# A change to a kernel

A Trainium2 kernel in raw Bass. Each change is traced through the code before it is run; then its result is given, and at the end why.

## The inputs

From the reference program:

~~~python
kernel_name = 'mk_prb_d2_jaxref_r8_069a81'
~~~

The reference program's inputs, by name, type and shape:

~~~text
L0_attn_x: float32 [1, 2048, 128]
L0_attn_Wq: float32 [128, 128]
L0_attn_Wk: float32 [128, 128]
L0_attn_Wv: float32 [128, 128]
L0_attn_Wo: float32 [128, 128]
L0_attn_bo: float32 [128]
L0_ffn_Wqkv: float32 [6, 128, 3072]
L0_ffn_q_scale: float32 [6, 64]
L0_ffn_k_scale: float32 [6, 64]
L0_ffn_Wo: float32 [6, 1024, 128]
L0_ffn_ln_g: float32 [6, 128]
L0_ffn_ln_b: float32 [6, 128]
L0_ffn_W1: float32 [6, 128, 682]
L0_ffn_b1: float32 [6, 682]
L0_ffn_W2: float32 [6, 341, 128]
L0_ffn_b2: float32 [6, 128]
L1_attn_theta_log: float32 [64]
L1_attn_nu_log: float32 [64]
L1_attn_gamma_log: float32 [64]
L1_attn_B_re: float32 [64, 128]
L1_attn_B_im: float32 [64, 128]
L1_attn_C_re: float32 [128, 64]
L1_attn_C_im: float32 [128, 64]
L1_attn_D: float32 [128]
L1_ffn_fast_b: float32 [16, 16]
L1_ffn_w_fc: float32 [512, 128]
L1_ffn_w_proj: float32 [128, 512]
L1_ffn_u: float32 [512, 16]
L1_ffn_v: float32 [16, 128]
L1_ffn_gate: float32 []
~~~

## The kernel

This version passes the check below. Parts that the changes do not touch are left out, as marked.

~~~python
from contextlib import ExitStack
import concourse.bass as bass
import numpy as np
from concourse import mybir
F32 = mybir.dt.float32
BF16 = mybir.dt.bfloat16
F32R = mybir.dt.float32r
I32 = mybir.dt.int32
HI_BITS = -4096
ALU = mybir.AluOpType
ACT = mybir.ActivationFunctionType
AX = mybir.AxisListType
P = 128
T = 2048
D = 128
NT = T // P
NG = 4
# ... lines 18 to 22 left out
WIN = 32
INNER = HEADS * DH
FF = int(D * 4 * 2 / 3)
# ... lines 26 to 29 left out
UNITS = NT * UT
BODY = 8
WCH = 2 * INNER // BANK
LAG = 5
# ... lines 34 to 39 stand in the diff
def program(nc, a, out):
    ctx = ExitStack()
    with ctx:
        def sb(name, shape, dt=F32):
            return ctx.enter_context(nc.sbuf_tensor(name, shape, dt))
        def sem(name):
            return ctx.enter_context(nc.semaphore(name))
        PS = ctx.enter_context(nc.psum_tensor("PS", [P, 8, BANK], F32))
# ... lines 48 to 51 left out
        ident = sb("ident", [P, P])
# ... lines 53 to 55 left out
        loaded_x = sem("loaded_x")
        loaded_const = sem("loaded_const")
        const_ready = sem("const_ready")
        ident_ready = sem("ident_ready")
        a_w = sb("a_w", [P, 4 * D])
        a_bo = sb("a_bo", [P, 1])
        a_maskf = sb("a_maskf", [P, 2, 2 * P])
# ... lines 63 to 68 stand in the diff
        l_fb = sb("l_fb", [16, 16])
        l_ut = sb("l_ut", [16, 512])
        l_v = sb("l_v", [16, D])
        loaded_a = sem("loaded_a")
        loaded_l = sem("loaded_l")
        wqkv = sb("wqkv", [P, 3 * INNER])
        wo = sb("wo", [P, HEADS // 2, D])
        w1 = sb("w1", [P, 2 * FF])
        w2 = sb("w2", [P, len(FCH), D])
# ... lines 78 to 83 left out
        loaded_tab, loaded_qkv, loaded_wo, loaded_mlp = (sem(n) for n in
                                                        ("loaded_tab", "loaded_qkv", "loaded_wo", "loaded_mlp"))
        w_hi = sb("w_hi", [P, 2 * INNER], F32R)
        w_lo = sb("w_lo", [P, 2 * INNER], F32R)
        w_cut = [sb(f"w_cut{i}", [P, BANK], I32) for i in range(2)]
        w_cut_ready, w_hi_ready, w_lo_ready = (sem(n) for n in ("w_cut_ready", "w_hi_ready", "w_lo_ready"))
        w = dict(PS=PS, XT=XT, XN=XN, X0=X0, X1=X1, ident=ident, ident_bf=ident_bf, mean_w=mean_w, eps_c=eps_c,
# ... lines 91 to 97 stand in the diff
        stage_norm_input(nc, a, w)
        stage_mixed_attention(nc, a, w)
        stage_layers(nc, a, w)
        stage_last_layer(nc, a, w, out)
def stage_norm_input(nc, a, m):
    PS, XT, XN, X0, X1 = m["PS"], m["XT"], m["XN"], m["X0"], m["X1"]
    with ExitStack() as ctx:
        def sb(name, shape, dt=F32):
            return ctx.enter_context(nc.sbuf_tensor(name, shape, dt))
        def sem(name):
            return ctx.enter_context(nc.semaphore(name))
        xin = sb("xin", [P, NT, D])
        sqr = sb("sqr", [P, T])
        turned = sem("turned")
        xt_ready = sem("xt_ready")
        mean_done = sem("mean_done")
        centred = sem("centred")
        squared = sem("squared")
        var_done = sem("var_done")
        logged = sem("logged")
        rstd_ready = sem("rstd_ready")
        xn_ready = sem("xn_ready")
        x0_set = sem("x0_set")
        x0_shifted = sem("x0_shifted")
        block = ctx.enter_context(nc.Block())
        @block.sync
        def _(sp):
            sp.dma_start(m["ident"][:, :], a["c_ident"]).then_inc(m["loaded_const"], 16)
# ... lines 126 to 137 left out
            sp.dma_start(flat(m["wo"][:, :, :]), a["l_wo"][0, :, :]).then_inc(m["loaded_wo"], 16)
            sp.dma_start(m["w1"][:, :], a["L0_ffn_W1"][0, :, :]).then_inc(m["loaded_mlp"], 16)
            sp.dma_start(flat(m["w2"][:, :, :]), a["l_w2"][0, :, :]).then_inc(m["loaded_mlp"], 16)
            sp.dma_start(m["par"][:, :], a["l_par"][0, :, :]).then_inc(m["loaded_mlp"], 16)
            for t, n in ((m["l_vec"], "l_vec"), (m["l_gate"], "l_gate"), (m["l_b"], "l_b"), (m["l_ct"], "l_ct"),
                         (m["l_fb"], "L1_ffn_fast_b"), (m["l_ut"], "l_ut"), (m["l_v"], "L1_ffn_v")):
                sp.dma_start(t[:, :], a[n]).then_inc(m["loaded_l"], 16)
            sp.dma_start(m["l_w"][:, :, :], a["l_w"]).then_inc(m["loaded_l"], 16)
        @block.gpsimd
        def _(pool):
            pool.memset(m["mean_w"][:, :], 1.0 / D).then_inc(m["const_ready"], 1)
# ... lines 149 to 168 left out
        def _(act):
            for g in range(NG):
                act.wait_ge(turned, 4 * g + 4)
                act.activation(XT[:, g * GT:(g + 1) * GT], PS[:, g, :], ACT.Copy).then_inc(xt_ready, 1)
# ... lines 173 to 176 left out
            def upper_w(c):
                act.wait_ge(m["w_cut_ready"], c + 1)
                act.activation(m["w_hi"][:, c * BANK:(c + 1) * BANK], m["w_cut"][c % 2][:, :].bitcast(F32), ACT.Copy)\
                   .then_inc(m["w_hi_ready"], 1)
# ... lines 181 to 184 left out
            act.activation(sqr[:, :], flat(PS[:, 0:4, :]), ACT.Ln, bias=m["eps_c"][:, 0:1]).then_inc(logged, 1)
            act.wait_ge(logged, 1)
            for h in range(2):
                half = sqr[:, h * T // 2:(h + 1) * T // 2]
                act.activation(half, half, ACT.Exp, scale=-0.5).then_inc(rstd_ready, 1)
            upper_w(2)
            upper_w(3)
            for g in range(NG):
                act.wait_ge(xn_ready, g + 1)
                act.activation(X0[64:128, PAD + 1 + g * GT:PAD + 1 + (g + 1) * GT],
                               XN[64:128, g * GT:(g + 1) * GT], ACT.Copy).then_inc(x0_shifted, 1)
        @block.vector
        def _(dve):
            dve.wait_ge(m["loaded_const"], 16)
            dve.tensor_copy(m["ident_bf"][:, :], m["ident"][:, :]).then_inc(m["ident_ready"], 1)
            for g in range(NG):
                dve.wait_ge(mean_done, g + 1)
                dve.tensor_tensor(XN[:, g * GT:(g + 1) * GT], XT[:, g * GT:(g + 1) * GT], PS[:, 4 + g, :],
                                  ALU.subtract).then_inc(centred, 1)
            def layernorm():
                dve.wait_ge(m["const_ready"], 4)
                for g in range(NG):
                    cols = slice(g * GT, (g + 1) * GT)
                    dve.wait_ge(rstd_ready, 1 + g // 2)
                    dve.tensor_tensor(XN[:, cols], XN[:, cols], sqr[:, cols], ALU.mult).then_inc(xn_ready, 1)
# ... lines 210 to 214 left out
            for c in range(WCH):
                w = m["wqkv"][:, c * BANK:(c + 1) * BANK]
                cut = m["w_cut"][c % 2]
                if c >= 2:
                    dve.wait_ge(m["w_hi_ready"], c - 1)
                dve.tensor_scalar(cut[:, :], w.bitcast(I32), HI_BITS, None, ALU.bitwise_and)\
                   .then_inc(m["w_cut_ready"], 1)
                dve.wait_ge(m["w_cut_ready"], c + 1)
                dve.tensor_tensor(m["w_lo"][:, c * BANK:(c + 1) * BANK], w, cut[:, :].bitcast(F32), ALU.subtract)\
                   .then_inc(m["w_lo_ready"], 1)
            layernorm()
def stage_mixed_attention(nc, a, m):
    PS, XT, XN, maskf, bmask = m["PS"], m["XT"], m["XN"], m["a_maskf"], m["a_bmask"]
    LH, E = 4, 8
# ... lines 229 to 233 left out
    PB = PS[0:LW, 1, :]
    SCO = PS[:, 2:4, :].rearrange("p b n -> p (b n)").rearrange("p (h n) -> p h n", h=LH)
    PTB = PS[:, 4:6, :].rearrange("p b n -> p (b n)")
# ... lines 237 to 239 left out
    OL = PS[:, 6, 2 * P + GW:2 * P + GW + LH * (E + 1)].rearrange("p (h e) -> p h e", h=LH)
    CX = PS[0:GW, 7, 0:GW + 1]
    with ExitStack() as ctx:
        def sb(name, shape, dt=F32):
            return ctx.enter_context(nc.sbuf_tensor(name, shape, dt))
        def sem(name):
            return ctx.enter_context(nc.semaphore(name))
# ... lines 247 to 303 left out
        def _(pe):
            def slot(b, k, on_):
                if on_(0):
# ... lines 307 to 311 left out
                    for h in range(LH):
                        last = pe.matmul(PB[:, h * P:(h + 1) * P], wq_z[:, h, :], x, start=True, stop=True)
                    last.then_inc(S["pe_proj"], 1)
                if on_(2):
# ... lines 316 to 318 left out
                    for h in range(LH):
                        for c in range(2):
                            last = pe.transpose(PTB[:, (2 * h + c) * P:(2 * h + c + 1) * P],
# ... lines 322 to 334 left out
                def scores(hs):
# ... lines 336 to 340 left out
                    for h in hs:
                        for c in range(2):
                            last = pe.matmul(SCO[:, h, c * P:(c + 1) * P], qz[j % 2][:, h, :],
# ... lines 344 to 369 left out
                if on_(2):
# ... lines 371 to 373 left out
                    for h in range(LH):
                        for c in range(2):
                            last = pe.matmul(OL[:, h, :], pt[:, (2 * h + c) * P:(2 * h + c + 1) * P],
# ... lines 377 to 438 left out
        def _(dve):
            def heads(x, n=GH):
                return x.rearrange("p (h e) -> p h e", h=n)
            def slot(b, k, on_):
# ... lines 443 to 448 left out
                def context(j, i):
# ... lines 450 to 456 left out
                    dve.reciprocal(cr[:, :], cd[:, :]).then_inc(S["dve_cra"], 1)
                    dve.wait_ge(S["dve_cra"], nb)
                    dve.scalar_tensor_tensor(out=cn[(i + 1) % 2][:, :], in0=cx[:, 0:GW], scalar=cr[:, 0:1],
                                             in1=bmask[:, :], op0=ALU.mult, op1=ALU.mult).then_inc(S["dve_cn"], 1)
                if on_(1):
# ... lines 462 to 465 left out
                    dve.tensor_reduce(mx[:, :], SCO, AX.X, ALU.max).then_inc(S["dve_mx"], 1)
                    dve.wait_ge(S["dve_mx"], n)
                    dve.wait_ge(S["act_ex"], n - 1)
                    dve.tensor_tensor(sm[:, :, :], SCO, mx[:, :].unsqueeze(2).to_broadcast([P, LH, 2 * P]),
                                      ALU.subtract).then_inc(S["dve_sm"], 1)
                if on_(0):
# ... lines 472 to 474 left out
                    dve.tensor_reduce(qs[i][:, :], heads(qe[i][:, :]), AX.X, ALU.add).then_inc(S["dve_qs"], 1)
                    dve.wait_ge(S["dve_qs"], n)
                    dve.wait_ge(S["pool_qf"], n - 2)
                    dve.reciprocal(qi[i][:, :], qs[i][:, :]).then_inc(S["dve_qi"], 1)
# ... lines 479 to 481 left out
                    dve.scalar_tensor_tensor(out=kf[i][:, :], in0=ke[i][:, :], scalar=1.0, in1=kp[i][:, :],
                                             op0=ALU.min, op1=ALU.add).then_inc(S["dve_kf"], 1)
# ... lines 484 to 487 left out
                if on_(1):
# ... lines 489 to 491 left out
                    dve.tensor_copy(oc[j % 4][:, LW:D], OG).then_inc(S["dve_og"], 1)
                if on_(2):
                    j = k - 2
                    n = n_(b, j)
                    dve.reciprocal(oi[:, :], OL[:, :, E]).then_inc(S["dve_oi"], 1)
# ... lines 497 to 500 left out
                if on_(3):
                    j = k - 3
                    cols = bass.ds(b * (TB * P) + j * P, P)
                    dve.scalar_tensor_tensor(out=XT[:, cols], in0=CT, scalar=m["a_bo"][:, 0:1], in1=XT[:, cols],
                                             op0=ALU.add, op1=ALU.add).then_inc(S["dve_xt"], 1)
# ... lines 506 to 516 left out
        def _(pool):
            def heads(x):
                return x.rearrange("p (h e) -> p h e", h=GH)
            def slot(b, k, on_):
                n = n_(b, k)
                i = k % 2
                if on_(0):
                    pool.wait_ge(S["pe_proj"], n - 2)
                    pool.tensor_tensor(xs[i][:, :], XN[:, bass.ds(b * (TB * P) + k * P, P)],
                                       ones[:, 0:1].to_broadcast([P, P]), ALU.mult).then_inc(S["pool_xs"], 1)
# ... lines 527 to 550 left out
            for v in vl:
                last = pool.memset(v[:, :, :], 1.0)
            last.then_inc(zeroed, 1)
            pool.wait_ge(zeroed, 1)
            pool.wait_ge(m["loaded_a"], 64)
            for h in range(LH):
                last = pool.tensor_copy(wq_z[:, h, h * E:(h + 1) * E], m["a_w"][:, h * E:(h + 1) * E])
            last.then_inc(zeroed, 1)
            pool.wait_ge(zeroed, 2)
            tiles(pool, slot)
def stage_layers(nc, a, m):
    PS, X0, X1 = m["PS"], m["X0"], m["X1"]
# ... lines 563 to 567 left out
    w_cut_ready, w_hi_ready, w_lo_ready = m["w_cut_ready"], m["w_hi_ready"], m["w_lo_ready"]
    QK = [PS[:, 0, :], PS[:, 1, :]]
    VB = PS[:, 2, :]
    TR = PS[:, 3, :]
    PO = PS[:, 4, :]
    SO = PS[:, 5:7, :]
    SC, OC, OE = 0, 2 * 2 * WIN, DH + 1
    AC = PS[:, 7, 0:P]
# ... lines 576 to 578 left out
    with ExitStack() as ctx:
        def sb(name, shape, dt=F32):
            return ctx.enter_context(nc.sbuf_tensor(name, shape, dt))
        def sem(name):
            return ctx.enter_context(nc.semaphore(name))
# ... lines 584 to 607 left out
        on = [sb(f"on{i}", [P, 2, 2, DH]) for i in range(2)]
        xc = sb("xc", [P, T])
        sqt = sb("sqt", [P, P])
        ve = sb("ve", [P, 1])
# ... lines 612 to 617 stand in the diff
            "sq_ready", "v_ready", "qkt_ready", "po_ready", "p_ready",
            "ss_ready", "qn_ready", "cm_ready", "qr_ready", "ri_ready", "on_ready", "mx_ready", "sm_ready",
            "kp_ready", "sg_ready", "rn_ready", "rs_ready")}
        S = unit_sems
        x_cut_ready, x_hi_ready, x_lo_ready = (sem(n) for n in ("x_cut_ready", "x_hi_ready", "x_lo_ready"))
        x_staged, tab_ready, lay_ready, x1_ready = (sem(n) for n in ("x_staged", "tab_ready", "lay_ready", "x1_ready"))
        mean_done, centred, squared, var_done, var_ready, rstd_ready, spread, scaled, xn_ready = (
            sem(n) for n in ("f_mean_done", "f_centred", "f_squared", "f_var_done", "f_var_ready", "f_rstd_ready",
                             "f_spread", "f_scaled", "f_xn_ready"))
        ha_done, hg_done, gl_ready, h_ready, mo_done, x0_ready = (
            sem(n) for n in ("ha_done", "hg_done", "gl_ready", "h_ready", "mo_done", "x0_ready"))
# ... lines 629 to 639 left out
        def layer_slots(eng, slot, l, after=None):
# ... lines 641 to 654 left out
        def _(sp):
# ... lines 656 to 658 left out
            def load_wo(l):
                sp.dma_start(flat(wo[:, :, :]), a["l_wo"][bass.ds(l, 1), :, :].rearrange("o p n -> p (o n)"))\
# ... lines 661 to 676 left out
        def _(pe):
# ... lines 678 to 684 left out
            def slot(l, b, k, on_):
# ... lines 686 to 698 left out
                def values(windows):
# ... lines 700 to 702 left out
                    for w in windows:
                        for h in range(2):
                            last = pe.matmul(VB[64 * h:64 * h + 64, w * P:(w + 1) * P],
# ... lines 706 to 711 left out
                if on_(3) or on_(4):
                    pe.wait_ge(S["po_ready"], n_po(l, b, k) - 1)
                    last = None
                    if on_(3):
                        j = k - 3
                        pe.wait_ge(S["p_ready"], n_unit(l, b, j))
                        for p in range(2):
                            last = pe.transpose(PO[:, p * P:(p + 1) * P], pr[j % 2][:, p, :], m["ident"][:, :])
                    if on_(4):
                        j = k - 4
                        pe.wait_ge(S["on_ready"], n_unit(l, b, j))
                        for p in range(2):
                            last = pe.transpose(PO[:, (2 + p) * P:(3 + p) * P],
                                                on[j % 2][:, p, :, :].rearrange("p a b -> p (a b)"), m["ident"][:, :])
                    last.then_inc(S["po_done"], 1)
                if on_(5):
# ... lines 728 to 732 left out
                    for p in range(2):
                        last = pe.matmul(AC, wo[:, 2 * g + p, :], po[(k - 1) % 2][:, (2 + p) * P:(3 + p) * P],
                                         start=(g == 0 and p == 0), stop=(g == UT - 1 and p == 1))
                    last.then_inc(S["wo_done"], 1)
                if on_(2):
# ... lines 738 to 740 left out
                    for p in range(4):
                        last = pe.transpose(TR[:, p * P:(p + 1) * P], qr[j % 2][:, p * P:(p + 1) * P], m["ident"][:, :])
                    last.then_inc(S["tr_done"], 1)
# ... lines 744 to 767 left out
                if on_(3):
                    j = k - 3
                    for p in range(2):
                        for w in range(4):
                            for h in range(2):
                                rows = slice(64 * h, 64 * h + 64)
                                last = pe.matmul(SO[WIN * w:WIN * w + WIN, h, OC + p * OE:OC + (p + 1) * OE],
# ... lines 775 to 782 left out
                if on_(2):
                    j = k - 2
                    g = j % UT
                    for p in range(2):
                        for w in range(4):
                            for h in range(2):
                                rows = slice(64 * h, 64 * h + 64)
                                last = pe.matmul(SO[WIN * w:WIN * w + WIN, h, SC + p * 64:SC + (p + 1) * 64],
# ... lines 791 to 804 left out
            def outp(l, g):
# ... lines 806 to 810 left out
                for c, (o, n) in enumerate(FCH):
                    last = pe.matmul(PS[:, 6 + g % 2, :], w2[0:n, c, :], hb[g % 2][c][0:n, :],
# ... lines 813 to 864 left out
        def _(act):
# ... lines 866 to 908 left out
            def upper_w(l, c):
                act.wait_ge(w_cut_ready, l * WCH + (c + 1))
                act.wait_ge(S["qk_done"], n_unit(l, 0, -1))
                act.activation(w_hi[:, c * BANK:(c + 1) * BANK], w_cut[c % 2][:, :].bitcast(F32), ACT.Copy)\
                   .then_inc(w_hi_ready, 1)
# ... lines 914 to 943 left out
        def _(dve):
# ... lines 945 to 954 left out
            def halve_x(l, b, t):
# ... lines 956 to 962 left out
                dve.tensor_tensor(x_lo[t % 2][:, :], x, x_cut[:, :].bitcast(F32), ALU.subtract).then_inc(x_lo_ready, 1)
            def halve_w(l, c):
# ... lines 965 to 967 left out
                dve.wait_ge(w_hi_ready, n - 2)
                dve.tensor_scalar(w_cut[c % 2][:, :], w.bitcast(I32), HI_BITS, None, ALU.bitwise_and)\
                   .then_inc(w_cut_ready, 1)
                dve.wait_ge(w_cut_ready, n)
                dve.wait_ge(S["qk_done"], n_unit(l, 0, -1))
                dve.tensor_tensor(w_lo[:, c * BANK:(c + 1) * BANK], w, w_cut[c % 2][:, :].bitcast(F32), ALU.subtract)\
                   .then_inc(w_lo_ready, 1)
            def centre(mu, n, c0):
                dve.wait_ge(mean_done, n)
                static = isinstance(c0, int)
                dve.tensor_tensor(xc[:, slice(c0, c0 + P) if static else bass.ds(c0, P)],
                                  X1[:, slice(PAD + c0, PAD + c0 + P) if static else bass.ds(c0 + PAD, P)],
                                  mu, ALU.subtract).then_inc(centred, 1)
            def variance(va, n):
                dve.wait_ge(var_done, n)
                dve.wait_ge(rstd_ready, n - 1)
                dve.tensor_scalar(ve[:, :], va, LN_EPS, None, ALU.add).then_inc(var_ready, 1)
            def scale(rb, n, cols):
                dve.wait_ge(spread, n)
                dve.wait_ge(squared, n)
                dve.tensor_tensor(xc[:, cols], xc[:, cols], rb, ALU.mult).then_inc(scaled, 1)
# ... lines 989 to 993 left out
            def slot(l, b, k, on_):
                sc = SO[:, :, SC:SC + P].rearrange("p h (r e) -> p h r e", r=2)
                o = SO[:, :, OC:OC + 2 * OE].rearrange("p h (r e) -> p h r e", e=OE)
                if on_(3):
                    j = k - 3
                    dve.wait_ge(S["s_done"], n_unit(l, b, j))
                    dve.tensor_reduce(mx[j % 2][:, :, :], sc, AX.X, ALU.max).then_inc(S["mx_ready"], 1)
                if on_(4):
                    j = k - 4
                    dve.wait_ge(S["pv_done"], n_unit(l, b, j))
                    dve.reciprocal(ri[j % 2][:, :, :], o[:, :, :, DH]).then_inc(S["ri_ready"], 1)
# ... lines 1005 to 1017 left out
                if on_(4):
# ... lines 1019 to 1021 left out
                    dve.tensor_tensor(on[j % 2][:, :, :, :].rearrange("p r h e -> p h r e"), o[:, :, :, 0:DH],
                                      ri[j % 2][:, :, :].unsqueeze(3).to_broadcast([P, 2, 2, DH]), ALU.mult)\
                       .then_inc(S["on_ready"], 1)
                if on_(2):
# ... lines 1026 to 1030 left out
                    dve.tensor_tensor(qr[j % 2][:, :], cm[j % 2][:, :], rs[j % 2][:, :], ALU.add)\
                       .then_inc(S["qr_ready"], 1)
                if on_(1):
# ... lines 1034 to 1038 left out
                    dve.tensor_tensor(heads(qn[i][:, :]), heads(QK[i]),
                                      rn[i][:, :].unsqueeze(2).to_broadcast([P, 8, DH]), ALU.mult)\
# ... lines 1041 to 1044 left out
                    for s in range(2):
                        last = dve.tensor_tensor(
                            heads(cm[i][:, 256 * s:256 * s + 256]), heads(qn[i][:, 256 * s:256 * s + 256]),
                            tab[(j // UT) % 2][:, 2 * s, :].unsqueeze(1).to_broadcast([P, 4, DH]), ALU.mult)
                    last.then_inc(S["cm_ready"], 1)
                if on_(0):
                    n = n_unit(l, b, k)
                    dve.wait_ge(S["sq_ready"], n)
                    dve.tensor_reduce(ss[k % 2][:, :], heads(sq[k % 2][:, :]), AX.X, ALU.add)\
# ... lines 1054 to 1062 left out
                if on_(5) and k % UT == 0:
                    j = k - 5
                    dve.wait_ge(S["wo_done"], n_unit(l, b, j))
                    t0 = b * (2 * P) + (j // UT) * P + PAD
                    for h in range(2):
# ... lines 1068 to 1073 stand in the diff
                for g in range(NG):
                    for c, (o, n) in enumerate(FCH):
                        i = 3 * g + c
                        dve.wait_ge(ha_done, l * (NG * 3) + (i + 1))
# ... lines 1078 to 1080 left out
                        dve.scalar_tensor_tensor(out=hb[g % 2][c][0:n, :], in0=PS[0:n, 2 * c, :],
                                                 scalar=par[0:n, 3 + c:3 + c + 1], in1=gl[i % 2][0:n, :],
                                                 op0=ALU.add, op1=ALU.mult).then_inc(h_ready, 1)
                        if i == 0:
                            variance(VA_E, last_tile)
                        if i == 2:
                            cols = slice((NT - 1) * P, NT * P)
                            scale(RB_E, last_tile, cols)
# ... lines 1089 to 1094 stand in the diff
                            halve_x(l + 1, 0, 0)
                if more:
                    first_slot(slot, l + 1)
                residual(l, NG - 1)
            def residual(l, g):
                dve.wait_ge(mo_done, l * NG + (g + 1))
                for h in range(2):
                    r = slice(64 * h, 64 * h + 64)
                    c0 = PAD + h + g * GT
                    dve.scalar_tensor_tensor(out=X0[r, c0:c0 + GT], in0=PS[r, 6 + g % 2, :], scalar=par[r, 2:3],
                                             in1=X1[r, c0:c0 + GT], op0=ALU.add, op1=ALU.add)\
                       .then_inc(x0_ready, 1)
            def layer(l, more):
                layer_slots(dve, slot, l)
                dve.wait_ge(loaded_mlp, l * 48 + 48)
                mlp(l, more)
# ... lines 1111 to 1116 left out
        def _(pool):
# ... lines 1118 to 1121 left out
            for q in qkt:
                last = pool.memset(q[:, 2:4, P:P + WIN], 0.0)
            last.then_inc(lay_ready, 1)
            pool.wait_ge(lay_ready, 1)
            pool.wait_ge(ready, 3)
            def stage(l, b, t):
                if not (isinstance(b, int) and b == 0 and t < 2):
                    pool.wait_ge(S["v_done"], n_unit(l, b, (t - 1) * UT - 1))
                pool.tensor_tensor(xs[t % 2][:, :], X0[:, bass.ds(b * (2 * P) + t * P, WIN + P)],
                                   ones[:, 0:1].to_broadcast([P, WIN + P]), ALU.mult).then_inc(x_staged, 1)
            def table(l, b, t):
                if not (isinstance(b, int) and b == 0 and t < 2):
                    pool.wait_ge(S["cm_ready"], n_unit(l, b, (t - 1) * UT - 1))
                pool.tensor_tensor(
                    tab[t % 2][:, :, :].rearrange("p (s c) e -> p s (c e)", s=2),
                    lay4[:, :].rearrange("p (s n) -> p s n", s=2),
                    rot[:, bass.ds(b * 2 + t, 1), :].to_broadcast([P, 2, 2 * DH]), ALU.mult).then_inc(tab_ready, 1)
# ... lines 1139 to 1142 left out
            def slot(l, b, k, on_):
                if k % UT == 3 and on_(8):
                    deviation(n_ln(l, b, k))
                if on_(1):
# ... lines 1147 to 1152 left out
                    for s in range(2):
                        for h in range(2):
# ... lines 1155 to 1157 left out
                            last = pool.tensor_tensor(
                                part(rs[i], h), part(qn[i], 1 - h),
                                tab[(j // UT) % 2][:, 2 * s + 1, 32 * h:32 * h + 32].unsqueeze(1)
                                .to_broadcast([P, 4, 32]), ALU.mult)
                    last.then_inc(S["rs_ready"], 1)
                if on_(0):
# ... lines 1164 to 1168 left out
                    pool.tensor_tensor(qkt[g][:, 2:4, 0:WIN], qkt[g][:, 2:4, P:P + WIN],
                                       kshift[:, 0:1].unsqueeze(2).to_broadcast([P, 2, WIN]), ALU.mult)\
# ... lines 1171 to 1178 left out
            def start(l, first):
# ... lines 1180 to 1182 left out
                pool.tensor_tensor(lay4[:, :], xpos[:, :], qks[:, bass.ds(l, 1), :].rearrange("p o n -> p (o n)"),
                                   ALU.mult).then_inc(lay_ready, 1)
# ... lines 1185 to 1188 left out
            def layer(l, more):
# ... lines 1190 to 1192 left out
                if more:
                    start(l + 1, False)
            start(0, True)
# ... lines 1196 to 1211 stand in the diff
            return ctx.enter_context(nc.sbuf_tensor(name, shape, dt))
        def sem(name):
            return ctx.enter_context(nc.semaphore(name))
        sqr = sb("l_sqr", [P, T])
# ... lines 1216 to 1228 stand in the diff
        ang = sb("l_ang", [P, 2])
        rev = sb("l_rev", [P, 2])
        sc2 = sb("l_sc2", [P, 2])
        ab = sb("l_ab", [P, 2])
        bs = sb("l_bs", [P, D])
        bt = sb("l_bt", [P, D])
        cs = sb("l_cs", [P, D])
# ... lines 1236 to 1239 left out
        yo = sb("l_yo", [P, NT, D])
        x1_set, v_step, a_step, p_step = sem("l_x1_set"), sem("l_v_step"), sem("l_a_step"), sem("l_p_step")
        mean_done, centred, squared, var_done, logged, rstd_ready, xn_ready = (
# ... lines 1243 to 1250 stand in the diff
        h_done, relu_ready, rr_ready, y_done, yd_ready, yt_ready, back_done, yo_ready, stored = (
            sem("l_" + n) for n in ("h_done", "relu_ready", "rr_ready", "y_done", "yd_ready", "yt_ready",
                                    "back_done", "yo_ready", "stored"))
# ... lines 1254 to 1259 left out
        def hidden_after(n):
            return range(n, n + 1) if n < NG * FC else range(0)
# ... lines 1262 to 1266 left out
                             yo[:, 4 * g:4 * g + 4, :]).then_inc(stored, 16)
            sp.wait_ge(stored, 16 * NG)
        @block.tensor
# ... lines 1270 to 1280 stand in the diff
                  .then_inc(var_done, 1)
                if g == 1:
# ... lines 1283 to 1293 stand in the diff
                pe.matmul(PS[:, 4 + g, :], bt[:, :], XN[:, g * GT:(g + 1) * GT], start=True, stop=True)\
                  .then_inc(bu_done, 1)
            pe.wait_ge(wlr_ready, 1)
            def hidden(i):
                g, c = i // FC, i % FC
                if i >= 2:
                    pe.wait_ge(relu_ready, i - 1)
                pe.matmul(PS[:, 6 + i % 2, :], wtt[:, c, :], XN[:, g * GT:(g + 1) * GT], start=True, stop=True)\
# ... lines 1302 to 1306 left out
            for n, (s, g) in enumerate(scan):
# ... lines 1308 to 1327 left out
            for g in range(NG):
                cols = slice(g * GT, (g + 1) * GT)
                pe.matmul(PS[:, g, :], cs[:, :], hs[:, cols], start=True, stop=False)
                pe.wait_ge(rr_ready, FC * (g + 1))
                for c in range(FC):
                    last = pe.matmul(PS[:, g, :], wtt[:, FC + c, :], rr[:, c, cols], start=False, stop=(c == FC - 1))
                last.then_inc(y_done, 1)
            for g in range(NG):
                pe.wait_ge(yt_ready, g + 1)
                for n in range(4 * g, 4 * g + 4):
                    last = pe.transpose(PS[:, 4 + g, (n % 4) * P:(n % 4 + 1) * P], yt[:, n * P:(n + 1) * P],
                                        m["ident"][:, :])
                last.then_inc(back_done, 1)
# ... lines 1341 to 1354 stand in the diff
                   .then_inc(squared, 1)
            act.wait_ge(bt_done, 1)
            act.activation(bt[:, :], PS[:, 0, 0:P], ACT.Copy).then_inc(a_step, 1)
            act.wait_ge(var_done, NG)
            act.activation(sqr[:, :], flat(PS[:, 4:8, :]), ACT.Ln, bias=m["eps_c"][:, 0:1]).then_inc(logged, 1)
            act.wait_ge(logged, 1)
# ... lines 1361 to 1369 stand in the diff
            for n, (s, g) in enumerate(scan):
                if g == NG - 1 and s < STEPS - 1:
                    act.wait_ge(pow_done, s + 1)
                    act.activation(la[:, s + 1, :], PS[:, 5, 0:2 * P], ACT.Copy).then_inc(pow_ready, 1)
                for i in hidden_after(n):
                    act.wait_ge(h_done, i + 1)
                    act.activation(rr[:, i % FC, i // FC * GT:(i // FC + 1) * GT], PS[:, 6 + i % 2, :], ACT.Relu)\
                       .then_inc(relu_ready, 1)
            for g in range(NG):
                act.wait_ge(back_done, g + 1)
                act.activation(yo[:, 4 * g:4 * g + 4, :].rearrange("p n d -> p (n d)"), PS[:, 4 + g, :], ACT.Copy)\
                   .then_inc(yo_ready, 1)
        @block.gpsimd
        def _(pool):
            for i in range(NG * FC):
                g, c = i // FC, i % FC
                r = rr[:, c, g * GT:(g + 1) * GT]
                pool.wait_ge(relu_ready, i + 1)
                pool.tensor_tensor(r, r, r, ALU.mult).then_inc(rr_ready, 1)
        @block.vector
        def _(dve):
            for g in range(NG):
                for h in range(2):
                    r = slice(64 * h, 64 * h + 64)
# ... lines 1394 to 1399 stand in the diff
                ins.then_inc(v_step, 1)
                dve.wait_ge(v_step, step[0])
            dve.wait_ge(lam_exp, 2)
            chain(dve.tensor_scalar(ang[:, 0:1], ex[:, 1:2], 1.0 / TWO_PI, None, ALU.mult))
            chain(dve.tensor_scalar(ang[:, 1:2], ex[:, 1:2], 1.0 / TWO_PI, 0.25, ALU.mult, ALU.add))
            chain(dve.tensor_scalar(ang[:, :], ang[:, :], ROUND, ROUND, ALU.add, ALU.subtract))
            for i in range(2):
                chain(dve.scalar_tensor_tensor(out=rev[:, i:i + 1], in0=ang[:, i:i + 1], scalar=-TP_HI,
                                               in1=ex[:, 1:2], op0=ALU.mult, op1=ALU.add))
            chain(dve.scalar_tensor_tensor(out=rev[:, :], in0=ang[:, :], scalar=-TP_LO, in1=rev[:, :],
                                           op0=ALU.mult, op1=ALU.add))
            chain(dve.tensor_scalar(rev[:, 1:2], rev[:, 1:2], float(np.pi / 2), None, ALU.add))
            dve.tensor_scalar(rev[:, :], rev[:, :], PI_F, -PI_F, ALU.min, ALU.max).then_inc(lam_sin, 1)
            for g in range(NG):
                cols = slice(g * GT, (g + 1) * GT)
                dve.wait_ge(mean_done, g + 1)
                dve.tensor_tensor(XN[:, cols], XT[:, cols], PS[:, g, :], ALU.subtract).then_inc(centred, 1)
            dve.tensor_scalar(bs[:, :], m["l_b"][:, :], ex[:, 2:3], None, ALU.mult).then_inc(bt_ready, 1)
            dve.wait_ge(lam_exp, 3)
            chain(dve.tensor_scalar(ab[:, 0:1], sc2[:, 1:2], ex[:, 3:4], None, ALU.mult))
            chain(dve.tensor_scalar(ab[:, 1:2], sc2[:, 0:1], ex[:, 3:4], m["l_vec"][:, 3:4], ALU.mult, ALU.mult))
            for h in range(2):
                chain(dve.tensor_scalar(sj[:, 64 * h:64 * h + 64], m["ident"][:, 64 - 64 * h:128 - 64 * h], ab[:, 1:2],
                                        None, ALU.mult))
            dve.scalar_tensor_tensor(out=la[:, 0, 0:P], in0=m["ident"][:, :], scalar=ab[:, 0:1], in1=sj[:, :],
                                     op0=ALU.mult, op1=ALU.add).then_inc(lam_set, 1)
# ... lines 1426 to 1454 stand in the diff
                if s == 0:
                    dve.wait_ge(bu_ready, NG)
                dve.wait_ge(sh_done, n + 1)
                dve.tensor_tensor(hs[:, cols], PS[:, n % 4, 0:(g + 1) * GT - lo], hs[:, cols], ALU.add)\
                   .then_inc(hs_ready, 1)
            for g in range(NG):
                cols = slice(g * GT, (g + 1) * GT)
                dve.wait_ge(y_done, g + 1)
                dve.scalar_tensor_tensor(out=tmp[g % 2][:, :], in0=XN[:, cols], scalar=m["l_vec"][:, 4:5],
                                         in1=PS[:, g, :], op0=ALU.mult, op1=ALU.add).then_inc(yd_ready, 1)
                dve.wait_ge(yd_ready, g + 1)
                dve.tensor_tensor(yt[:, cols], XT[:, cols], tmp[g % 2][:, :], ALU.add).then_inc(yt_ready, 1)
# ... lines 1467 to 1554 left out
~~~

## The check

Each version is built for the chip and then run in the instruction-level simulator with its race detector on. The run must end, and the outputs must be finite and agree with the reference within bounds. A version can fail by a data race, a semaphore race, a deadlock, NaN or inf, wrong values, a read of memory that it has not written, or a refusal by the build. The simulator fills memory that was never written with NaN and refuses most reads of bytes that still belong to an earlier tile. The race detector takes semaphore waits and drains, with what follows from them, as order. Queue order serves between TensorE's matmuls and transposes, except in the row-tile case below; on another engine it does not order a compute instruction's write after an earlier compute instruction's read, whatever the distance. It also counts as data races, when nothing orders them, two engines on one PSUM bank and 32-partition quadrant, reads included; two matmuls from different row tiles of one tiling mode into one bank and quadrant; and two Pool instructions in which different Q7 cores both read or both write the same 16 partitions, the cores being counted from each operand's start partition. A wait on an engine's compute instruction covers its earlier compute instructions. Most reads of SBUF or PSUM bytes last written under another tensor's name are refused, padding included.

## Change 1, to the kernel above

~~~diff
--- before.py
+++ after.py
@@ -34,6 +34,9 @@
 CREDIT = 8
 MASKED = -1.0e30
 LN_EPS = 1e-5
+ROUND = 12582912.0
+FH = 512
+FC = FH // P
 NPAR = 3 + 2 * len(FCH)
 def flat(ap):
     return ap.rearrange("p a b -> p (a b)")
@@ -63,6 +66,8 @@
         a_bmask = sb("a_bmask", [96, 96])
         l_w = sb("l_w", [P, 8, P])
         l_vec = sb("l_vec", [P, 5])
+        l_wfin = sb("l_wfin", [P, 8, P])
+        l_wfin_ready = sem("l_wfin_ready")
         l_gate = sb("l_gate", [P, 1])
         l_b = sb("l_b", [P, D])
         l_ct = sb("l_ct", [P, D])
@@ -91,7 +96,8 @@
                       loaded_x=loaded_x, loaded_const=loaded_const, const_ready=const_ready,
                       ident_ready=ident_ready, a_w=a_w, a_bo=a_bo,
                       a_maskf=a_maskf, a_bmask=a_bmask, w_hi=w_hi, w_lo=w_lo, w_cut=w_cut,
-                      w_cut_ready=w_cut_ready, w_hi_ready=w_hi_ready, w_lo_ready=w_lo_ready, l_w=l_w, l_vec=l_vec, l_gate=l_gate, l_b=l_b,
+                      w_cut_ready=w_cut_ready, w_hi_ready=w_hi_ready, w_lo_ready=w_lo_ready,
+                      l_w=l_w, l_wfin=l_wfin, l_wfin_ready=l_wfin_ready, l_vec=l_vec, l_gate=l_gate, l_b=l_b,
                       l_ct=l_ct, l_fb=l_fb, l_ut=l_ut, l_v=l_v, loaded_a=loaded_a, loaded_l=loaded_l, wqkv=wqkv, wo=wo, w1=w1,
                       w2=w2, par=par, qks=qks, xpos=xpos, rot=rot, kshift=kshift, maskf=maskf,
                       loaded_tab=loaded_tab, loaded_qkv=loaded_qkv, loaded_wo=loaded_wo, loaded_mlp=loaded_mlp)
@@ -612,6 +618,12 @@
         rl = sb("rl", [P, 1])
         gl = [sb(f"gl{i}", [P, GT]) for i in range(2)]
         hb = [[sb(f"hb{i}_{c}", [P, GT]) for c in range(len(FCH))] for i in range(2)]
+        wsum = sb("wsum", [P, 2 * FC])
+        wsc = sb("wsc", [P, 2 * FC])
+        wsr = sb("wsr", [P, 2 * FC])
+        ptot = sb("ptot", [P, 1])
+        wfin = m["l_wfin"]
+        scale_step, scale_ready, tern_step = sem("scale_step"), sem("scale_ready"), sem("tern_step")
         ready = sem("ready")
         unit_sems = {n: sem("u_" + n) for n in (
             "qk_done", "v_done", "tr_done", "pv_done", "s_done", "wo_done", "po_done",
@@ -1068,6 +1080,22 @@
                         r = slice(64 * h, 64 * h + 64)
                         dve.tensor_tensor(X1[r, bass.ds(t0 + h, P)], AC[r, :], X0[r, bass.ds(t0 + h, P)], ALU.add)\
                            .then_inc(x1_ready, 1)
+            def ternary_scales():
+                step = [0]
+                def chain(ins):
+                    step[0] += 1
+                    ins.then_inc(scale_step, 1)
+                    dve.wait_ge(scale_step, step[0])
+                dve.wait_ge(m["loaded_l"], 16 * 8)
+                lw = m["l_w"]
+                chain(dve.scalar_tensor_tensor(out=wfin[:, :, :], in0=lw[:, :, :], scalar=-1.0, in1=lw[:, :, :],
+                                               op0=ALU.mult, op1=ALU.max))
+                chain(dve.tensor_reduce(wsum[:, :], wfin[:, :, :], AX.X, ALU.add))
+                chain(dve.tensor_reduce(ptot[:, :], wsum[:, FC:2 * FC], AX.X, ALU.add))
+                chain(dve.tensor_scalar(wsc[:, 0:FC], wsum[:, 0:FC], 1.0 / D, 1e-5, ALU.mult, ALU.max))
+                chain(dve.tensor_scalar(wsc[:, FC:2 * FC], ptot[:, 0:1].to_broadcast([P, FC]), 1.0 / FH, 1e-5,
+                                        ALU.mult, ALU.max))
+                dve.reciprocal(wsr[:, :], wsc[:, :]).then_inc(scale_ready, 1)
             def mlp(l, more):
                 last_tile = l * NT + (NT + CREDIT)
                 centre(MU_E, last_tile, (NT - 1) * P)
@@ -1089,6 +1117,8 @@
                             affine(l, last_tile, cols)
                         if c == 0 and g > 0:
                             residual(l, g - 1)
+                        if not more and i == 3:
+                            ternary_scales()
                         if more and i in (3, 5, 7, 9):
                             halve_w(l + 1, i // 2 - 1)
                         if more and i == 8:
@@ -1196,16 +1226,28 @@
             with pool.Fori(0, DEPTH - 1) as l:
                 layer(l, True)
             layer(DEPTH - 1, False)
+            pool.wait_ge(scale_ready, 1)
+            lw, wide = m["l_w"], [P, 2 * FC, P]
+            steps = (
+                lambda: pool.tensor_tensor(wfin[:, :, :], lw[:, :, :], wsr[:, :].unsqueeze(2).to_broadcast(wide),
+                                           ALU.mult),
+                lambda: pool.tensor_scalar(wfin[:, :, :], wfin[:, :, :], ROUND, None, ALU.add),
+                lambda: pool.tensor_scalar(wfin[:, :, :], wfin[:, :, :], ROUND, None, ALU.subtract),
+                lambda: pool.tensor_scalar(wfin[:, :, :], wfin[:, :, :], -1.0, 1.0, ALU.max, ALU.min),
+                lambda: pool.tensor_tensor(wfin[:, :, :], wfin[:, :, :], lw[:, :, :], ALU.subtract),
+                lambda: pool.tensor_tensor(wfin[:, :, :], wfin[:, :, :], lw[:, :, :], ALU.add))
+            for n, op in enumerate(steps):
+                op().then_inc(tern_step, 1)
+                pool.wait_ge(tern_step, n + 1)
+            pool.tensor_tensor(wfin[:, :, :], wfin[:, :, :], wsc[:, :].unsqueeze(2).to_broadcast(wide), ALU.mult)\
+                .then_inc(m["l_wfin_ready"], 1)
 def stage_last_layer(nc, a, m, out):
     PS, XT, XN, X0 = m["PS"], m["XT"], m["XN"], m["X0"]
     HID = 64
-    FH = 512
-    FC = FH // P
     STEPS = T.bit_length() - 1
     TWO_PI = 2.0 * np.pi
     TP_HI = float(np.float32(6.28125))
     TP_LO = float(np.float32(TWO_PI - 6.28125))
-    ROUND = 12582912.0
     PI_F = float(np.nextafter(np.float32(np.pi), np.float32(0)))
     with ExitStack() as ctx:
         def sb(name, shape, dt=F32):
@@ -1216,13 +1258,6 @@
         hs = sb("l_hs", [P, T])
         rr = sb("l_rr", [P, FC, T])
         lw = m["l_w"]
-        wabs = sb("l_wabs", [P, 2 * FC, P])
-        wt = sb("l_wt", [P, 2 * FC, P])
-        wsum = sb("l_wsum", [P, 2 * FC])
-        wsc = sb("l_wsc", [P, 2 * FC])
-        wsr = sb("l_wsr", [P, 2 * FC])
-        ptot = sb("l_ptot", [P, 1])
-        wfin = sb("l_wfin", [P, 2 * FC, P])
         wtt = sb("l_wtt", [P, 2 * FC, P])
         t1 = sb("l_t1", [16, FH])
         ex = sb("l_ex", [P, 4])
@@ -1243,8 +1278,8 @@
             sem("l_" + n) for n in ("mean_done", "centred", "squared", "var_done", "logged", "rstd_ready", "xn_ready"))
         lam_exp, lam_sin, lam_set, pow_done, pow_ready = (
             sem("l_" + n) for n in ("lam_exp", "lam_sin", "lam_set", "pow_done", "pow_ready"))
-        babs, wfin_ready, wt_done, wt_ready, bt_done, bt_ready, t1_done, t1_ready, lr_done, wlr_ready = (
-            sem("l_" + n) for n in ("babs", "wfin_ready", "wt_done", "wt_ready", "bt_done", "bt_ready",
+        wt_done, wt_ready, bt_done, bt_ready, t1_done, t1_ready, lr_done, wlr_ready = (
+            sem("l_" + n) for n in ("wt_done", "wt_ready", "bt_done", "bt_ready",
                                     "t1_done", "t1_ready", "lr_done", "wlr_ready"))
         c_ready, bu_done, bu_ready, sh_done, hs_ready = (
             sem("l_" + n) for n in ("c_ready", "bu_done", "bu_ready", "sh_done", "hs_ready"))
@@ -1270,11 +1305,19 @@
         def _(pe):
             pe.wait_ge(m["loaded_l"], 16 * 8)
             pe.matmul(PS[0:16, 4, :], m["l_fb"][:, :], m["l_ut"][:, :], start=True, stop=True).then_inc(t1_done, 1)
-            pe.wait_ge(x1_set, 2 * NG)
-            for g in range(NG):
+            pe.wait_ge(m["l_wfin_ready"], 1)
+            for c in range(2 * FC):
+                last = pe.transpose(PS[:, 6 + c // 4, (c % 4) * P:(c % 4 + 1) * P], m["l_wfin"][:, c, :],
+                                    m["ident"][:, :])
+            last.then_inc(wt_done, 1)
+            pe.wait_ge(t1_ready, 1)
+            pe.matmul(PS[:, 5, :], m["l_v"][:, :], t1[:, :], start=True, stop=True).then_inc(lr_done, 1)
+            for g in range(NG):
+                pe.wait_ge(x1_set, 2 * g + 2)
                 pe.matmul(PS[:, g, :], m["mean_w"][:, :], XT[:, g * GT:(g + 1) * GT], start=True, stop=True)\
                   .then_inc(mean_done, 1)
-            pe.wait_ge(t1_ready, 1)
+            pe.wait_ge(wt_ready, 1)
+            pe.wait_ge(wlr_ready, 1)
             for g in range(NG):
                 pe.wait_ge(squared, g + 1)
                 pe.matmul(PS[:, 4 + g, :], m["mean_w"][:, :], sqr[:, g * GT:(g + 1) * GT], start=True, stop=True)\
@@ -1283,11 +1326,6 @@
                     pe.wait_ge(centred, NG)
                     pe.wait_ge(bt_ready, 1)
                     pe.transpose(PS[:, 0, 0:P], bs[:, :], m["ident"][:, :]).then_inc(bt_done, 1)
-            pe.matmul(PS[:, 1, :], m["l_v"][:, :], t1[:, :], start=True, stop=True).then_inc(lr_done, 1)
-            pe.wait_ge(wfin_ready, 1)
-            for c in range(2 * FC):
-                last = pe.transpose(PS[:, 2 + c // 4, (c % 4) * P:(c % 4 + 1) * P], wfin[:, c, :], m["ident"][:, :])
-            last.then_inc(wt_done, 1)
             pe.wait_ge(a_step, 1)
             for g in range(NG):
                 pe.wait_ge(xn_ready, g + 1)
@@ -1341,14 +1379,16 @@
         @block.scalar
         def _(act):
             act.wait_ge(m["loaded_l"], 16 * 8)
+            act.wait_ge(t1_done, 1)
+            act.activation(t1[:, :], PS[0:16, 4, :], ACT.Copy, scale=m["l_gate"][0:16, 0:1]).then_inc(t1_ready, 1)
             act.activation(ex[:, 0:3], m["l_vec"][:, 0:3], ACT.Exp).then_inc(lam_exp, 1)
             act.wait_ge(lam_exp, 1)
             act.activation(ex[:, 3:4], ex[:, 0:1], ACT.Exp, scale=-1.0).then_inc(lam_exp, 1)
-            act.activation(wabs[:, :, :], lw[:, :, :], ACT.Abs).then_inc(babs, 1)
+            act.wait_ge(wt_done, 1)
+            act.activation(wtt[:, :, :].rearrange("p c n -> p (c n)"), flat(PS[:, 6:8, :]), ACT.Copy)\
+               .then_inc(wt_ready, 1)
             act.wait_ge(lam_sin, 1)
             act.activation(sc2[:, :], rev[:, :], ACT.Sin).then_inc(lam_exp, 1)
-            act.wait_ge(t1_done, 1)
-            act.activation(t1[:, :], PS[0:16, 4, :], ACT.Copy, scale=m["l_gate"][0:16, 0:1]).then_inc(t1_ready, 1)
             for g in range(NG):
                 act.wait_ge(centred, g + 1)
                 act.activation(sqr[:, g * GT:(g + 1) * GT], XN[:, g * GT:(g + 1) * GT], ACT.Square)\
@@ -1361,9 +1401,6 @@
             for h in range(2):
                 half = sqr[:, h * T // 2:(h + 1) * T // 2]
                 act.activation(half, half, ACT.Exp, scale=-0.5).then_inc(rstd_ready, 1)
-            act.wait_ge(wt_done, 1)
-            act.activation(wtt[:, :, :].rearrange("p c n -> p (c n)"), flat(PS[:, 2:4, :]), ACT.Copy)\
-               .then_inc(wt_ready, 1)
             for g in range(NG):
                 act.wait_ge(bu_done, g + 1)
                 act.activation(hs[:, g * GT:(g + 1) * GT], PS[:, 4 + g, :], ACT.Copy).then_inc(bu_ready, 1)
@@ -1394,6 +1431,10 @@
                     c0 = g * GT
                     dve.tensor_tensor(XT[r, c0:c0 + GT], XT[r, c0:c0 + GT],
                                       X0[r, PAD + h + c0:PAD + h + c0 + GT], ALU.add).then_inc(x1_set, 1)
+            dve.wait_ge(lr_done, 1)
+            dve.wait_ge(wt_ready, 1)
+            w = wtt[:, 0:FC, :].rearrange("p c n -> p (c n)")
+            dve.tensor_tensor(w, w, PS[:, 5, :], ALU.add).then_inc(wlr_ready, 1)
             step = [0]
             def chain(ins):
                 step[0] += 1
@@ -1426,29 +1467,10 @@
             dve.scalar_tensor_tensor(out=la[:, 0, P:2 * P], in0=m["ident"][:, :], scalar=ab[:, 0:1], in1=sj[:, :],
                                      op0=ALU.mult, op1=ALU.subtract).then_inc(lam_set, 1)
             dve.tensor_scalar(cs[:, :], m["l_ct"][:, :], m["l_vec"][:, 3:4], None, ALU.mult).then_inc(c_ready, 1)
-            dve.wait_ge(babs, 1)
-            chain(dve.tensor_reduce(wsum[:, :], wabs[:, :, :], AX.X, ALU.add))
-            chain(dve.tensor_reduce(ptot[:, :], wsum[:, FC:2 * FC], AX.X, ALU.add))
-            chain(dve.tensor_scalar(wsc[:, 0:FC], wsum[:, 0:FC], 1.0 / D, 1e-5, ALU.mult, ALU.max))
-            chain(dve.tensor_scalar(wsc[:, FC:2 * FC], ptot[:, 0:1].to_broadcast([P, FC]), 1.0 / FH, 1e-5,
-                                    ALU.mult, ALU.max))
-            chain(dve.reciprocal(wsr[:, :], wsc[:, :]))
-            wide = [P, 2 * FC, P]
-            chain(dve.tensor_tensor(wt[:, :, :], lw[:, :, :], wsr[:, :].unsqueeze(2).to_broadcast(wide), ALU.mult))
-            chain(dve.tensor_scalar(wt[:, :, :], wt[:, :, :], ROUND, ROUND, ALU.add, ALU.subtract))
-            chain(dve.tensor_scalar(wt[:, :, :], wt[:, :, :], -1.0, 1.0, ALU.max, ALU.min))
-            chain(dve.tensor_tensor(wt[:, :, :], wt[:, :, :], lw[:, :, :], ALU.subtract))
-            chain(dve.tensor_tensor(wt[:, :, :], wt[:, :, :], lw[:, :, :], ALU.add))
-            dve.tensor_tensor(wfin[:, :, :], wt[:, :, :], wsc[:, :].unsqueeze(2).to_broadcast(wide), ALU.mult)\
-               .then_inc(wfin_ready, 1)
             for g in range(NG):
                 cols = slice(g * GT, (g + 1) * GT)
                 dve.wait_ge(rstd_ready, 1 + g // 2)
                 dve.tensor_tensor(XN[:, cols], XN[:, cols], sqr[:, cols], ALU.mult).then_inc(xn_ready, 1)
-            dve.wait_ge(lr_done, 1)
-            dve.wait_ge(wt_ready, 1)
-            w = wtt[:, 0:FC, :].rearrange("p c n -> p (c n)")
-            dve.tensor_tensor(w, w, PS[:, 1, :], ALU.add).then_inc(wlr_ready, 1)
             for n, (s, g) in enumerate(scan):
                 lo = max(g * GT, 1 << s)
                 cols = slice(lo, (g + 1) * GT)
~~~

### Trace

1. Hunks in diff order.
- Globals: `ROUND`, `FH = 512`, `FC = 4` move to module level.
- `program`: `l_wfin` [128, 8, 128] (4096 B per partition) and the semaphore `l_wfin_ready`; both enter the dict.
- `stage_layers`: `wsum`, `wsc`, `wsr` [128, 8], `ptot` [128, 1], and `scale_step`, `scale_ready`, `tern_step`.
- Vector, layers: `ternary_scales()`, called at `not more and i == 3`.
- Pool, layers: seven ops on `wfin` after the last layer.
- Last stage: seven tensors and two semaphores go.
- PE, last: weight transposes move to banks 6-7, the `l_v` matmul to bank 5, and both come before the means; the means wait `2 * g + 2`; variance waits `wt_ready` and `wlr_ready`.
- ACT, last: `t1` goes first, Abs goes, and the `wtt` copy moves early and reads banks 6-7.
- DVE, last: the `wlr` add moves up and reads bank 5; the ternary chain goes.

2. Names. `FC` in `stage_layers` gives 2*FC = 8, equal to the middle dim of `l_w`. `t1` still uses `FH`, now global. `wabs`, `wt`, `babs` and `wfin_ready` have no printed use left in the last stage, and PE reads `m["l_wfin"]`. All names resolve.

3. Space. The last stage loses three 4096 B tensors and its small ones and carries the 4096 B outer one, so it shrinks by about 8 KiB. The earlier stages grow by 4 KiB plus about 100 B. `stage_layers` has tensors in omitted lines, so its total cannot be formed. The printed last stage alone holds `l_rr` at 4*2048*4 = 32 KiB plus several 8 KiB tensors, and it fitted with 8 KiB more than now. Nothing printed shows an overflow. Four semaphores come in and two go out.

4. `ternary_scales` data. Is `l_w` loaded? `dve.wait_ge(m["loaded_l"], 16 * 8)` matches seven small loads plus `l_w`, which is 8 DMAs * 16 = 128. The first op writes all of `wfin` as max(-w, w) = |w|, all in fp32 SBUF. The reduce gives [128, 8] into `wsum`, and the next takes columns 4:8 into `ptot`. The two `wsc` halves cover 0:8, and `reciprocal` writes all of `wsr`. `chain` increments and waits 1, 2, 3, 4, 5. The Trainium skill's VectorE page says the DRAIN does not make a same-engine read-after-write safe, and each dependent op here has its semaphore wait. `scale_ready` follows on the sixth op.

5. Is it called once? `mlp(l, more)` reaches i = 3 (g = 1, c = 0) with `more` False only in the final layer, outside the loop, so the absolute values 1..5 hold. It waits only on a finished load and on itself, so PE, which awaits `h_ready`, is delayed and not blocked.

6. Pool side. `pool.wait_ge(scale_ready, 1)` stands after `layer(DEPTH - 1, False)`. Could DVE need Pool before i = 3? Anything it needs from Pool is in that layer's body, which Pool issues before this wait. DVE reaches i = 3 without any of the new Pool ops, so no cycle forms.

7. Pool ordering. `scale_ready` comes from the last DVE op and covers the earlier `wfin` write, its reduction read, `wsc`, and the `loaded_l` wait. Steps 1 to 6 increment `tern_step` and wait for 1..6 between them. All operands start at partition 0, so each core keeps its own 16 partitions. No operand is in PSUM. The seventh op reads `wfin` after wait 6 and increments `l_wfin_ready`.

8. Values. Rounding was add and subtract in one op. It is now two ops with an fp32 store between, and the engines compute in fp32, so the intermediate is the same. Clip, minus w, plus w and times `wsc` keep their order and operands. Weight values match the old ones.

9. Stage boundary. The last Pool multiply reads `wsc` with no wait after it in that block, and the last stage may place new tensors there. Does the block end order it? In the base kernel `layernorm()` ends one block by writing `XN`, and the next block's Pool reads `XN` behind only `pe_proj >= n - 2`, which is no bar at first. The passing version therefore needs the block exit to order engines, and that likely covers `wsc`. PE has `pe.wait_ge(m["l_wfin_ready"], 1)` as well.

10. PE start of the last stage. The bank 4 matmul raises `t1_done`. Eight transposes fill bank 6 (c 0..3) and bank 7 (c 4..7), 512 columns each, then `wt_done`. `t1_ready` is awaited, and bank 5 gets `l_v`'s product, then `lr_done`. Means fill banks 0..3.

11. ACT against PE. ACT reads bank 4 for `t1` while PE writes 6-7, so the banks are disjoint. It reads 6-7 after `wt_done` while PE writes 5 or 0-3. Variance writes 4..7 only after `wt_ready` and `wlr_ready`, and bank 4's reader is covered by `t1_ready`, awaited earlier. Bank 5's reader is the DVE add, covered by `wlr_ready`.

12. DVE add. It waits `lr_done` and `wt_ready`, then updates `wtt[:, 0:4, :]` from bank 5, 512 elements on both sides, one PSUM input. ACT's write is complete by `wt_ready`, and PE reads `wtt` after `wlr_ready`. No conflict.

13. Means with the narrowed wait. DVE increments `x1_set` once per half: g = 0 needs 2, g = 1 needs 4, g = 3 needs 8. Columns of group g are complete at 2g + 2. DVE subtracts from bank g after `mean_done` g + 1 while PE writes a later bank.

14. Deadlock walk. ACT: `t1_done`, `lam_exp` 1 and 2, `wt_done`, `wt_ready`, then `lam_sin`. DVE: `x1_set` to 8, `lr_done`, `wt_ready`, `wlr_ready`, `lam_exp` 2, `lam_sin`, then `mean_done`. PE's means need only `x1_set`, so they precede its `wlr_ready` wait harmlessly. ACT then raises `lam_exp` 3 and squares behind `centred`; PE's variance waits on `squared`; `bt_ready` precedes DVE's wait for 3. The walk ends with every wait met.

15. Removed waits. PE's later `wlr_ready` no longer implies `lam_set` and `c_ready`. Does another wait? PE waits `xn_ready` g + 1, and those DVE ops follow the `la` and `cs` writes, so `la`, `cs` and earlier are covered. ACT's removed `wt_done` ordered only the `wtt` copy; its `hs` writes wait `bu_done`. DVE's removed `wt_ready` stood after `rstd_ready` 2, which already covers ACT's reads of `XN`.

16. Bank reuse later. `bu` writes banks 4..7 after `xn_ready`, which follows `rstd_ready`, which follows ACT's Ln read of 4..7. Bank 0's transpose waits `centred` NG, and its ACT read is closed by `pe.wait_ge(a_step, 1)`. Banks 1-3 now have only the mean readers, closed by that same `centred` wait. Hidden products in banks 6-7 depend on `bu_ready` waits in left-out lines that the change does not touch.

17. Weighing. The riskiest new access is variance overwriting banks 4..7 after their three readers; the pair `wt_ready` and `wlr_ready`, with `t1_ready` before, closes it. What remains is the unseen SBUF total in the layer stage. The forecast is a pass.

Verdict before the run: it passes the check (chance of passing: 88 in 100).

### Result

The version passed the check.

## Why change 1 passed

A near version deadlocked:

~~~text
DeadlockException: Deadlock detected!
simulate(): machine quiescent with 41 timeline(s) still parked — deadlock:
  core 0 I-10064: parked on SemWait { wait: SyncWait { sync_type: semaphore, id: 250, ant_name: Some("l_yo_ready"), wait_mode: sem_ge_imm, wait_value: Some(1), wait_reg: None }, receive_overhead_ns: 0 }
  core 0 I-10097: parked on SemWait { wait: SyncWait { sync_type: semaphore, id: 231, ant_name: Some("l_wt_ready"), wait_mode: sem_ge_imm, wait_value: Some(1), wait_reg: None }, receive_overhead_ns: 12 }
[cut]
~~~

From that version to this one:

~~~diff
--- before.py
+++ after.py
@@ -1385,9 +1385,9 @@
             act.wait_ge(lam_exp, 1)
             act.activation(ex[:, 3:4], ex[:, 0:1], ACT.Exp, scale=-1.0).then_inc(lam_exp, 1)
-            act.wait_ge(lam_sin, 1)
-            act.activation(sc2[:, :], rev[:, :], ACT.Sin).then_inc(lam_exp, 1)
             act.wait_ge(wt_done, 1)
             act.activation(wtt[:, :, :].rearrange("p c n -> p (c n)"), flat(PS[:, 6:8, :]), ACT.Copy)\
                .then_inc(wt_ready, 1)
+            act.wait_ge(lam_sin, 1)
+            act.activation(sc2[:, :], rev[:, :], ACT.Sin).then_inc(lam_exp, 1)
             for g in range(NG):
                 act.wait_ge(centred, g + 1)
~~~

The easiest place to break was the order of two waits on the scalar queue, because the change moved the vector wait `dve.wait_ge(wt_ready, 1)` ahead of the angle chain. That chain ends in `.then_inc(lam_sin, 1)`, so `lam_sin` now comes only after `wt_ready`. The passing version has `act.wait_ge(wt_done, 1)` and the `wtt` copy with `.then_inc(wt_ready, 1)` before `act.wait_ge(lam_sin, 1)`. `wt_done` comes from PE, which needs only `l_wfin_ready` and earlier waits there, none of them fed by `lam_sin`.

The near version put `act.wait_ge(lam_sin, 1)` first. Scalar then waited for vector's `lam_sin`, while vector waited at `dve.wait_ge(wt_ready, 1)` for the copy behind scalar's wait. The message shows I-10097 parked on `l_wt_ready` at 1. It names no engine, and both PE and vector wait on that semaphore. The number is only 33 above that of I-10064, and PE's block follows the sync block, so this is likely PE's `pe.wait_ge(wt_ready, 1)` after the means, a consequence. The vector wait and the scalar wait likely lie in the cut part. I-10064 on `l_yo_ready` is likely the store at the end of the stage, a consequence.

The rule is in the code: each engine's stream meets its waits in order, so an increment placed behind a wait cannot feed that wait.

On a chip. No chip run of this version is shown, and a pass in the simulator leaves that open.

The trace in hindsight. The forecast was right. Step 14 decided it: it walks scalar as "`wt_done`, `wt_ready`, then `lam_sin`" and vector through `wt_ready` before `lam_sin`, the order that the near version reversed. Step 17 named the variance writes to banks 4..7 as riskiest. Their waits do hold, but the near run points to the scalar order, which step 14 had closed.

Step 3 left the SBUF total open, and the build settles it. Step 6 rested on left-out Pool lines and step 16 on left-out hidden-product lines; the pass supports both. Step 9 inferred ordering at the block exit from the base kernel, and the pass agrees in the simulator.

To carry over. When a wait is moved earlier on one engine, list every increment that now sits behind it, and check that the engine which must satisfy the wait does not first wait for one of them.
